# Layernorm of the 19 wide user groups moved off TensorE and PSUM onto DVE 32×32 transposes with GpSimd centring and scaling; narrow last group kept on the old path; `h_full` overlaid on `h_lo`

A Trainium2 kernel in raw Bass, reviewed for correctness before it was run.

## The reference

~~~python
import numpy as np
import jax
import jax.numpy as jnp
def _softmax(x, axis=-1):
    return jax.nn.softmax(x, axis=axis)
def _gelu(x):
    return jax.nn.gelu(x, approximate=True)
def _silu(x):
    return jax.nn.silu(x)
def _sigmoid(x):
    return jax.nn.sigmoid(x)
def _layernorm(x, axis=-1, eps=1e-05):
    m = jnp.mean(x, axis=axis, keepdims=True)
    v = jnp.var(x, axis=axis, keepdims=True)
    return (x - m) / jnp.sqrt(v + eps)
def _scatter_add(tgt, idx, src, axis=0):
    return tgt.at[idx].add(src)
def _segment_sum(src, seg, n):
    return jax.ops.segment_sum(src, seg, n)
kernel_name = 'mk_adj_resnorm_d1_adj_r2_b98219'
def setup_inputs(seed: int=0):
    np.random.seed(seed)
    _w = jnp.asarray
    def _rec_inputs():
        import jax
        import jax.numpy as jnp
        _gk = jax.random.key(seed)
        x = -8.776e-05 + 1 * jax.random.normal(jax.random.fold_in(_gk, 1), (10000, 128), jnp.float32)
        _a = jax.random.bernoulli(jax.random.fold_in(_gk, 2), 0.0016, (10000, 10000))
        _a = jnp.logical_or(_a, jnp.eye(10000, dtype=bool))
        _af = _a.astype(jnp.float32)
        _af = _af * jax.random.uniform(jax.random.fold_in(_gk, 3), (10000, 10000), jnp.float32, 0.05, 1)
        adj = _af
        return (x, adj)
    x, adj = _rec_inputs()
    def _L0_gnn_setup():
        import jax, jax.numpy as jnp
        import numpy as np
        N_USER = 10000
        N_ITEM = 10000
        HID = 128
        key = jax.random.key(seed)
        k1, k2, k3, k4, k5, k6, k7 = jax.random.split(key, 7)
        scale = 1.0 / np.sqrt(HID)
        return {'user_feat': jax.random.normal(k1, (N_USER, HID), dtype=jnp.float32), 'item_feat': jax.random.normal(k2, (N_ITEM, HID), dtype=jnp.float32), 'adj': jax.random.uniform(k3, (N_USER, N_ITEM), dtype=jnp.float32), 'W_item': jax.random.uniform(k4, (HID, HID), dtype=jnp.float32, minval=-scale, maxval=scale), 'b_item': jax.random.uniform(k5, (HID,), dtype=jnp.float32, minval=-scale, maxval=scale), 'W_user': jax.random.uniform(k6, (HID, HID), dtype=jnp.float32, minval=-scale, maxval=scale), 'b_user': jax.random.uniform(k7, (HID,), dtype=jnp.float32, minval=-scale, maxval=scale)}
    _L0_gnn_all = _L0_gnn_setup()
    _L0_gnn_in = {k: v for k, v in _L0_gnn_all.items() if k in ('item_feat', 'W_item', 'b_item', 'W_user', 'b_user')}
    del _L0_gnn_all
    return {'x': x, 'adj': adj, 'L0_gnn_item_feat': _L0_gnn_in['item_feat'], 'L0_gnn_W_item': _L0_gnn_in['W_item'], 'L0_gnn_b_item': _L0_gnn_in['b_item'], 'L0_gnn_W_user': _L0_gnn_in['W_user'], 'L0_gnn_b_user': _L0_gnn_in['b_user']}
def reference(x, adj, L0_gnn_item_feat, L0_gnn_W_item, L0_gnn_b_item, L0_gnn_W_user, L0_gnn_b_user):
    import jax
    import jax.numpy as jnp
    def _L0_gnn_ref(user_feat, item_feat, adj, W_item, b_item, W_user, b_user):
        import jax, jax.numpy as jnp
        import numpy as np
        N_USER = 10000
        N_ITEM = 10000
        HID = 128
        h = item_feat @ W_item.T + b_item
        b = user_feat @ W_user.T + b_user
        return jax.nn.relu(adj @ h + b)
    x = _layernorm(x + _L0_gnn_ref(x, L0_gnn_item_feat, adj, L0_gnn_W_item, L0_gnn_b_item, L0_gnn_W_user, L0_gnn_b_user), axis=-1)
    return x
_drawn_inputs = setup_inputs
def setup_inputs(seed=0):
    import zlib
    import numpy as np
    out = dict(_drawn_inputs(seed))
    spreads = {}
    factors = {}
    for name, (base, spread) in spreads.items():
        noise = np.random.default_rng([zlib.crc32(name.encode()), seed]).standard_normal(out[name].shape)
        drawn = base * np.exp(spread * noise) if base else spread * noise
        out[name] = jnp.asarray(drawn.astype(out[name].dtype))
    for name, factor in factors.items():
        out[name] = (out[name] * factor).astype(out[name].dtype)
    return out
~~~

## The kernel before

This version passed the check below.

~~~python
from contextlib import ExitStack
import concourse.bass as bass
from concourse import mybir
F32 = mybir.dt.float32
F32R = mybir.dt.float32r
ALU = mybir.AluOpType
ACT = mybir.ActivationFunctionType
P = 128
N_USER = 10000
N_ITEM = 10000
HID = 128
EPS = 1e-5
WIDE = 512
NARROW = N_USER % WIDE
GROUPS = N_USER // WIDE + 1
LOOP_PAIRS = (GROUPS - 4) // 2
BLOCKS = WIDE // P
FULL = N_ITEM // P
TAIL = N_ITEM - FULL * P
USER = FULL
PER_TILE = 4
TILES = (FULL + 2) // PER_TILE
LAST = TILES - 1
LAST_FULL = FULL - LAST * PER_TILE
AT_USER, AT_FULL = 1, 2
PACK_HI, PACK_LO, PACK_HI_AGAIN = 0, 32, 64
PACKS = (PACK_HI, PACK_LO, PACK_HI_AGAIN)
HALVES = ((0, 2), (2, PER_TILE))
STEPS = TILES + 1
ADJ_RING = 5
PART_RING = 4
ITEM_RING = 4
H_RING = 4
H_PS_RING = 4
LEAD = 4
WARM = 5
RELU_AT = 4
ADD_X_AT = 5
TURN_AT = 7
STATS_AT, MOMENTS_AT = 8, 9
STD_AT = 11
RSTD_AT, SHIFT_AT = 12, 13
NORM_AT = 15
LOAD_X_AT = 10
STORE_AT = 2
def later(g, n):
    return not isinstance(g, int) or g >= n
def width(g):
    return NARROW if isinstance(g, int) and g == GROUPS - 1 else WIDE
def blocks(g):
    return -(-width(g) // P)
def adj_count(g, t):
    return g * 16 * (TILES // ADJ_RING) + 16 * (t // ADJ_RING + 1)
def steps_to(g, t):
    if t < 0:
        return steps_to(g - 1, TILES + t)
    return g * STEPS + t + 2 + (1 if t == LAST else 0)
def full_chunks(t):
    return PER_TILE if t < LAST else LAST_FULL
def chunk(t, c):
    if t < LAST:
        return t * PER_TILE + c
    return USER if c == AT_USER else t * PER_TILE + c - AT_FULL
def parts(g, t):
    steps = steps_to(g, t)
    if t == LAST:
        return [(range(AT_USER, AT_FULL), steps - 1), (range(AT_FULL, PER_TILE), steps)]
    if t == 0 and not later(g, 1):
        return [(range(*HALVES[0]), steps - 1), (range(*HALVES[1]), steps)]
    return [(range(PER_TILE), steps)]
def gnn_kernel(nc, adj_t, adj_tail, x_t, adj_narrow, tail_narrow, x_narrow, item_t, weights, out):
    with ExitStack() as ctx:
        def sb(name, shape, dt=F32):
            return ctx.enter_context(nc.sbuf_tensor(name, shape, dt))
        def psum(name, shape):
            return ctx.enter_context(nc.psum_tensor(name, shape, F32))
        def sem(name):
            return ctx.enter_context(nc.semaphore(name))
        adj = sb("adj", [P, ADJ_RING, PER_TILE, WIDE])
        adj_hi = sb("adj_hi", [P, PART_RING, PER_TILE, WIDE], F32R)
        adj_lo = sb("adj_lo", [P, PART_RING, PER_TILE, WIDE], F32R)
        tail_in = sb("tail_in", [P, WIDE])
        tail_pack = sb("tail_pack", [P, WIDE], F32R)
        xg = sb("xg", [P, WIDE])
        h_hi = sb("h_hi", [P, USER + 1, HID], F32R)
        h_lo = sb("h_lo", [P, USER + 1, HID], F32R)
        h_pack = sb("h_pack", [P, HID], F32R)
        h_full = sb("h_full", [P, H_RING, PER_TILE, HID])
        items = sb("items", [P, ITEM_RING, PER_TILE * P])
        w_all = sb("w_all", [P, 2 * HID + 2])
        bias_item = sb("bias_item", [P, HID])
        eps = sb("eps", [P, 1])
        ident = sb("ident", [P, P])
        stats = sb("stats", [P, BLOCKS, 6])
        moments = sb("moments", [P, BLOCKS, 2])
        std = sb("std", [P, BLOCKS])
        rstd = sb("rstd", [P, BLOCKS])
        shift = sb("shift", [P, BLOCKS])
        items_tail = items[:, LAST % ITEM_RING, LAST_FULL * P:LAST_FULL * P + P]
        z_t = items[:, 0, :]
        normed = items[:, 1, :].rearrange("p (b n) -> p b n", b=BLOCKS)
        w_item = w_all[:, 0:HID]
        w_user = w_all[:, HID:2 * HID]
        bias_user = w_all[:, 2 * HID:2 * HID + 1]
        b_item = w_all[:, 2 * HID + 1:2 * HID + 2]
        acc = [psum(f"acc{i}", [P, 512]) for i in range(2)]
        z_ps = psum("z_ps", [P, BLOCKS, HID])
        h_ps = [psum(f"h_ps{i}", [P, PER_TILE, HID]) for i in range(H_PS_RING)]
        bias_ps = psum("bias_ps", [P, HID])
        adj_landed = [sem(f"adj_landed{i}") for i in range(ADJ_RING)]
        half_landed = sem("half_landed")
        item_landed = [sem(f"item_landed{i}") for i in range(ITEM_RING)]
        items_tail_landed = sem("items_tail_landed")
        tail_landed = sem("tail_landed")
        x_landed = sem("x_landed")
        weights_landed = sem("weights_landed")
        out_stored = sem("out_stored")
        ident_zeroed = sem("ident_zeroed")
        ident_ready = sem("ident_ready")
        items_tail_zeroed = sem("items_tail_zeroed")
        tail_in_zeroed = sem("tail_in_zeroed")
        pads_ready = sem("pads_ready")
        bias_spread = sem("bias_spread")
        bias_ready = sem("bias_ready")
        h_product = sem("h_product")
        h_full_made = sem("h_full_made")
        w_hi_made = sem("w_hi_made")
        w_lo_made = sem("w_lo_made")
        h_hi_made = sem("h_hi_made")
        h_lo_made = sem("h_lo_made")
        h_pack_made = sem("h_pack_made")
        hi_made = sem("hi_made")
        lo_made = sem("lo_made")
        tile_done = sem("tile_done")
        relu_done = sem("relu_done")
        z_added = sem("z_added")
        z_turned = sem("z_turned")
        stats_done = sem("stats_done")
        moments_done = sem("moments_done")
        std_done = sem("std_done")
        rstd_done = sem("rstd_done")
        shift_done = sem("shift_done")
        out_ready = sem("out_ready")
        block = ctx.enter_context(nc.Block())
        @block.sync
        def _(sp):
            def load_items(t):
                if t >= ITEM_RING:
                    sp.wait_ge(h_product, t - ITEM_RING + 1)
                n = full_chunks(t) * P
                sp.dma_start(items[:, t % ITEM_RING, 0:n],
                             item_t[:, t * PER_TILE * P:t * PER_TILE * P + n]).then_inc(item_landed[t % ITEM_RING], 16)
            def load_items_tail():
                sp.wait_ge(items_tail_zeroed, 1)
                for at in PACKS:
                    sp.dma_start(items_tail[:, at:at + TAIL], item_t[:, FULL * P:N_ITEM]).then_inc(items_tail_landed, 16)
            def load_adj(g, t):
                if later(g, 1) or t >= ADJ_RING:
                    sp.wait_ge(lo_made, steps_to(g, t - ADJ_RING))
                n = full_chunks(t)
                u = width(g)
                tail_rows = adj_tail[g] if u == WIDE else tail_narrow
                full_rows = adj_t[g] if u == WIDE else adj_narrow
                if t == LAST:
                    if not later(g, 1):
                        sp.wait_ge(tail_in_zeroed, 1)
                    for at in PACKS:
                        sp.dma_start(tail_in[at:at + TAIL, 0:u], tail_rows).then_inc(tail_landed, 16)
                sp.dma_start(adj[:, t % ADJ_RING, PER_TILE - n:PER_TILE, 0:u],
                             full_rows[:, t * PER_TILE:t * PER_TILE + n, :]).then_inc(adj_landed[t % ADJ_RING], 16)
            def load_first_halves():
                for (a, b), landed in zip(HALVES, (half_landed, adj_landed[0])):
                    sp.dma_start(adj[:, 0, a:b, :], adj_t[0, :, a:b, :]).then_inc(landed, 16)
            def load_x(g):
                if later(g, 1):
                    sp.wait_ge(z_added, g)
                u = width(g)
                sp.dma_start(xg[:, 0:u], x_t[g] if u == WIDE else x_narrow).then_inc(x_landed, 16)
            def store(g):
                sp.wait_ge(out_ready, g + 1)
                n = blocks(g)
                sp.dma_start(out[g, :, 0:n, :], normed[:, 0:n, :]).then_inc(out_stored, 16)
            def load_group(g):
                for t in range(TILES):
                    if t == STORE_AT and later(g, 2):
                        store(g - 2)
                    if t == LOAD_X_AT:
                        load_x(g)
                    load_adj(g, t)
            for t in range(LEAD):
                load_items(t)
            load_first_halves()
            load_items(LEAD)
            load_adj(0, 1)
            load_items(LEAD + 1)
            for t in range(2, TILES):
                if t + LEAD < TILES:
                    load_items(t + LEAD)
                if t + LEAD == LAST:
                    load_items_tail()
                if t == LOAD_X_AT:
                    load_x(0)
                load_adj(0, t)
            load_group(1)
            with sp.Fori(1, LOOP_PAIRS + 1) as i:
                load_group(2 * i)
                load_group(2 * i + 1)
            load_group(GROUPS - 2)
            load_group(GROUPS - 1)
            store(GROUPS - 2)
            store(GROUPS - 1)
            sp.wait_ge(out_stored, 16 * GROUPS)
        @block.tensor
        def _(pe):
            def warm_up():
                pe.wait_ge(ident_ready, 1)
                for b in range(WARM):
                    nc.tensor.matmul(z_ps[:, b % BLOCKS, :], ident[:, :], ident[:, :], start=True, stop=True)
            def spread_bias():
                pe.wait_ge(weights_landed, 16)
                nc.tensor.matmul(bias_ps[:, :], b_item.to_broadcast([P, P]), ident[:, :],
                                 start=True, stop=True).then_inc(bias_spread, 1)
            def project_items(t):
                pe.wait_ge(item_landed[t % ITEM_RING], 16 * (t // ITEM_RING + 1))
                if t >= H_PS_RING:
                    pe.wait_ge(h_full_made, t - H_PS_RING + 1)
                n = full_chunks(t)
                for c in range(n):
                    mm = nc.tensor.matmul(h_ps[t % H_PS_RING][:, c, :], items[:, t % ITEM_RING, c * P:c * P + P],
                                          w_item, start=True, stop=True)
                if t == LAST:
                    pe.wait_ge(items_tail_landed, 16 * len(PACKS))
                    mm = nc.tensor.matmul(h_ps[t % H_PS_RING][:, n, :], items_tail, w_item,
                                          start=True, stop=True)
                mm.then_inc(h_product, 1)
            def tile_product(g, t, parity):
                s = t % PART_RING
                u = width(g)
                into = acc[parity][:, 0:u]
                for places, steps in parts(g, t):
                    pe.wait_ge(hi_made, steps)
                    for c in places:
                        k = chunk(t, c)
                        nc.tensor.matmul(into, h_hi[:, k, :], adj_hi[:, s, c, 0:u], start=(k == 0), stop=False)
                        nc.tensor.matmul(into, h_lo[:, k, :], adj_hi[:, s, c, 0:u], start=False, stop=False)
                    pe.wait_ge(lo_made, steps)
                    if t == LAST and AT_USER in places:
                        nc.tensor.matmul(into, h_pack[:, :], tail_pack[:, 0:u], start=False, stop=False)
                    for c in places:
                        mm = nc.tensor.matmul(into, h_hi[:, chunk(t, c), :], adj_lo[:, s, c, 0:u],
                                              start=False, stop=(t == LAST and c == PER_TILE - 1))
                mm.then_inc(tile_done, 1)
            def turn_back(g):
                pe.wait_ge(z_added, g + 1)
                if later(g, 1):
                    pe.wait_ge(out_ready, g)
                for b in range(blocks(g)):
                    mm = nc.tensor.transpose(z_ps[:, b, :], z_t[:, b * P:b * P + P], ident[:, :])
                mm.then_inc(z_turned, 1)
            def group(g, parity):
                if later(g, 2):
                    pe.wait_ge(relu_done, g - 1)
                for t in range(TILES):
                    if t == TURN_AT:
                        turn_back(g - 1)
                    tile_product(g, t, parity)
            warm_up()
            spread_bias()
            for t in range(LEAD):
                project_items(t)
            for t in range(TILES):
                if t >= 1 and t + LEAD - 1 < TILES:
                    project_items(t + LEAD - 1)
                if t == LAST:
                    pe.wait_ge(w_lo_made, 1)
                    pe.wait_ge(h_pack_made, 1)
                pe.wait_ge(h_lo_made, t + 1)
                tile_product(0, t, 0)
            pe.wait_ge(pads_ready, 1)
            group(1, 1)
            with pe.Fori(1, LOOP_PAIRS + 1) as i:
                group(2 * i, 0)
                group(2 * i + 1, 1)
            group(GROUPS - 2, 0)
            group(GROUPS - 1, 1)
            turn_back(GROUPS - 1)
        @block.scalar
        def _(act):
            def split_hi(g, t):
                a, s = t % ADJ_RING, t % PART_RING
                u = width(g)
                start = 0
                if later(g, 1) or t >= PART_RING:
                    act.wait_ge(tile_done, g * TILES + t - PART_RING + 1)
                if t == LAST:
                    act.wait_ge(tail_landed, 16 * len(PACKS) * (g + 1))
                    nc.scalar.copy(tail_pack[:, 0:u], tail_in[:, 0:u])
                    act.wait_ge(x_landed, 16 * (g + 1))
                    nc.scalar.copy(adj_hi[:, s, AT_USER, 0:u], xg[:, 0:u]).then_inc(hi_made, 1)
                    start = AT_FULL
                act.wait_ge(adj_landed[a], adj_count(g, t))
                nc.scalar.copy(adj_hi[:, s, start:, 0:u], adj[:, a, start:, 0:u]).then_inc(hi_made, 1)
            def split_hi_half(half):
                a, b = HALVES[half]
                act.wait_ge(adj_landed[0] if half else half_landed, 16)
                nc.scalar.copy(adj_hi[:, 0, a:b, :], adj[:, 0, a:b, :]).then_inc(hi_made, 1)
            def split_h(t):
                n = full_chunks(t)
                act.wait_ge(h_full_made, t + 1)
                if t == LAST:
                    nc.scalar.copy(h_pack[:, :], h_full[:, t % H_RING, n, :])
                nc.scalar.copy(h_hi[:, t * PER_TILE:t * PER_TILE + n, :],
                               h_full[:, t % H_RING, 0:n, :]).then_inc(h_hi_made, 1)
            def relu(g, parity):
                act.wait_ge(tile_done, (g + 1) * TILES)
                if later(g, 1):
                    act.wait_ge(z_turned, g)
                u = width(g)
                nc.scalar.activation(z_t[:, 0:u], acc[parity][:, 0:u], ACT.Relu,
                                     bias=bias_user).then_inc(relu_done, 1)
            def deviation(g):
                act.wait_ge(moments_done, g + 1)
                nc.scalar.activation(std[:, :], moments[:, :, 1], ACT.Sqrt, bias=eps[:, 0:1]).then_inc(std_done, 1)
            def normalise(g):
                act.wait_ge(shift_done, g + 1)
                if later(g, 1):
                    act.wait_ge(out_stored, 16 * g)
                for b in range(blocks(g)):
                    ins = nc.scalar.activation(normed[:, b, :], z_ps[:, b, :], ACT.Identity,
                                               bias=shift[:, b:b + 1], scale=rstd[:, b:b + 1])
                ins.then_inc(out_ready, 1)
            def group(g, parity):
                for t in range(TILES):
                    split_hi(g, t)
                    if t == RELU_AT:
                        relu(g - 1, 1 - parity)
                    if t == STD_AT:
                        deviation(g - 1)
                    if t == NORM_AT:
                        normalise(g - 1)
            act.dma_start(w_all[:, :], weights).then_inc(weights_landed, 16)
            for t in range(LEAD - 1):
                split_h(t)
            split_hi_half(0)
            split_hi_half(1)
            for t in range(1, TILES):
                if t == LAST:
                    act.wait_ge(weights_landed, 16)
                    nc.scalar.copy(h_hi[:, USER, :], w_user).then_inc(w_hi_made, 1)
                split_hi(0, t)
                if t + LEAD - 2 < TILES:
                    split_h(t + LEAD - 2)
            act.wait_ge(pads_ready, 1)
            group(1, 1)
            with act.Fori(1, LOOP_PAIRS + 1) as i:
                group(2 * i, 0)
                group(2 * i + 1, 1)
            group(GROUPS - 2, 0)
            group(GROUPS - 1, 1)
            relu(GROUPS - 1, 1)
            deviation(GROUPS - 1)
            normalise(GROUPS - 1)
        @block.gpsimd
        def _(pool):
            nc.gpsimd.memset(ident[:, :], 0.0).then_inc(ident_zeroed, 1)
            pool.wait_ge(ident_zeroed, 1)
            nc.gpsimd.affine_select(out=ident[:, :], in_=ident[:, :], compare_op=ALU.not_equal, fill=1.0,
                                    base=0, pattern=[[-1, P]], channel_multiplier=1).then_inc(ident_ready, 1)
            for t in range(TILES):
                n = full_chunks(t)
                k = t * PER_TILE
                if t == LAST - LEAD:
                    pool.wait_ge(h_product, LAST - ITEM_RING + 1)
                    nc.gpsimd.memset(items_tail, 0.0).then_inc(items_tail_zeroed, 1)
                pool.wait_ge(h_hi_made, t + 1)
                nc.gpsimd.tensor_tensor(h_lo[:, k:k + n, :], h_full[:, t % H_RING, 0:n, :],
                                        h_hi[:, k:k + n, :].bitcast(F32), ALU.subtract).then_inc(h_lo_made, 1)
            again = slice(PACK_HI_AGAIN, PACK_HI_AGAIN + TAIL)
            pool.wait_ge(h_lo_made, TILES)
            nc.gpsimd.tensor_tensor(h_pack[again, :], h_full[again, LAST % H_RING, LAST_FULL, :],
                                    h_pack[again, :].bitcast(F32), ALU.subtract).then_inc(h_pack_made, 1)
            pool.wait_ge(h_pack_made, 1)
            pool.wait_ge(w_hi_made, 1)
            nc.gpsimd.tensor_tensor(h_lo[:, USER, :], w_user, h_hi[:, USER, :].bitcast(F32),
                                    ALU.subtract).then_inc(w_lo_made, 1)
        @block.vector
        def _(dve):
            def add_item_bias(t):
                n = full_chunks(t) + (1 if t == LAST else 0)
                s = t % H_RING
                if t >= H_RING:
                    dve.wait_ge(h_lo_made, t - H_RING + 1)
                dve.wait_ge(h_product, t + 1)
                nc.vector.tensor_tensor(h_full[:, s, 0:n, :], h_ps[t % H_PS_RING][:, 0:n, :],
                                        bias_item[:, None, :].to_broadcast([P, n, HID]),
                                        ALU.add).then_inc(h_full_made, 1)
            def split_lo(g, t):
                a, s = t % ADJ_RING, t % PART_RING
                u = width(g)
                start = 0
                if t == LAST:
                    low = slice(PACK_LO, PACK_LO + TAIL)
                    dve.wait_ge(hi_made, steps_to(g, t) - 1)
                    nc.vector.tensor_tensor(tail_pack[low, 0:u], tail_in[low, 0:u],
                                            tail_pack[low, 0:u].bitcast(F32), ALU.subtract)
                    nc.vector.tensor_tensor(adj_lo[:, s, AT_USER, 0:u], xg[:, 0:u],
                                            adj_hi[:, s, AT_USER, 0:u].bitcast(F32),
                                            ALU.subtract).then_inc(lo_made, 1)
                    start = AT_FULL
                dve.wait_ge(hi_made, steps_to(g, t))
                nc.vector.tensor_tensor(adj_lo[:, s, start:, 0:u], adj[:, a, start:, 0:u],
                                        adj_hi[:, s, start:, 0:u].bitcast(F32), ALU.subtract).then_inc(lo_made, 1)
            def split_lo_half(half):
                a, b = HALVES[half]
                dve.wait_ge(hi_made, half + 1)
                nc.vector.tensor_tensor(adj_lo[:, 0, a:b, :], adj[:, 0, a:b, :],
                                        adj_hi[:, 0, a:b, :].bitcast(F32), ALU.subtract).then_inc(lo_made, 1)
            def add_x(g):
                dve.wait_ge(relu_done, g + 1)
                u = width(g)
                nc.vector.tensor_tensor(z_t[:, 0:u], z_t[:, 0:u], xg[:, 0:u], ALU.add).then_inc(z_added, 1)
            def statistics(g):
                dve.wait_ge(z_turned, g + 1)
                for b in range(blocks(g)):
                    ins = nc.vector.bn_stats(stats[:, b, :], z_ps[:, b, :])
                ins.then_inc(stats_done, 1)
            def aggregate(g):
                if later(g, 1):
                    dve.wait_ge(out_ready, g)
                dve.wait_ge(stats_done, g + 1)
                dve.nop(nofuse=True)
                for b in range(blocks(g)):
                    ins = nc.vector.bn_aggr(moments[:, b, :], stats[:, b, :])
                ins.then_inc(moments_done, 1)
            def reciprocal(g):
                dve.wait_ge(std_done, g + 1)
                nc.vector.reciprocal(rstd[:, :], std[:, :]).then_inc(rstd_done, 1)
            def mean_shift(g):
                dve.wait_ge(rstd_done, g + 1)
                nc.vector.scalar_tensor_tensor(out=shift[:, :], in0=moments[:, :, 0], scalar=-1.0,
                                               in1=rstd[:, :], op0=ALU.mult, op1=ALU.mult).then_inc(shift_done, 1)
            def group(g):
                for t in range(TILES):
                    split_lo(g, t)
                    if t == ADD_X_AT:
                        add_x(g - 1)
                    if t == STATS_AT:
                        statistics(g - 1)
                    if t == MOMENTS_AT:
                        aggregate(g - 1)
                    if t == RSTD_AT:
                        reciprocal(g - 1)
                    if t == SHIFT_AT:
                        mean_shift(g - 1)
            nc.vector.memset(tail_in[:, :], 0.0).then_inc(tail_in_zeroed, 1)
            nc.vector.memset(eps[:, :], EPS).then_inc(pads_ready, 1)
            dve.wait_ge(bias_spread, 1)
            nc.vector.tensor_copy(bias_item[:, :], bias_ps[:, :]).then_inc(bias_ready, 1)
            dve.wait_ge(bias_ready, 1)
            for t in range(LEAD):
                add_item_bias(t)
            split_lo_half(0)
            split_lo_half(1)
            for t in range(1, TILES):
                split_lo(0, t)
                if t + LEAD - 1 < TILES:
                    add_item_bias(t + LEAD - 1)
            group(1)
            with dve.Fori(1, LOOP_PAIRS + 1) as i:
                group(2 * i)
                group(2 * i + 1)
            group(GROUPS - 2)
            group(GROUPS - 1)
            add_x(GROUPS - 1)
            statistics(GROUPS - 1)
            aggregate(GROUPS - 1)
            reciprocal(GROUPS - 1)
            mean_shift(GROUPS - 1)
def kernel(x, adj, L0_gnn_item_feat, L0_gnn_W_item, L0_gnn_b_item, L0_gnn_W_user, L0_gnn_b_user):
    import numpy as np
    import concourse.bacc as bacc
    from concourse.bass_utils import run_bass_kernel_spmd
    full = FULL * P
    wide = N_USER - NARROW
    adj, x = np.asarray(adj), np.asarray(x)
    groups = adj[:wide].reshape(GROUPS - 1, WIDE, N_ITEM)
    arrays = {
        "adj_t": np.ascontiguousarray(groups[:, :, :full].reshape(GROUPS - 1, WIDE, FULL, P).transpose(0, 3, 2, 1)),
        "adj_tail": np.ascontiguousarray(groups[:, :, full:].transpose(0, 2, 1)),
        "x_t": np.ascontiguousarray(x[:wide].reshape(GROUPS - 1, WIDE, HID).transpose(0, 2, 1)),
        "adj_narrow": np.ascontiguousarray(adj[wide:, :full].reshape(NARROW, FULL, P).transpose(2, 1, 0)),
        "tail_narrow": np.ascontiguousarray(adj[wide:, full:].T),
        "x_narrow": np.ascontiguousarray(x[wide:].T),
        "item_t": np.ascontiguousarray(np.asarray(L0_gnn_item_feat).T),
        "weights": np.concatenate([np.asarray(L0_gnn_W_item).T, np.asarray(L0_gnn_W_user).T,
                                   np.asarray(L0_gnn_b_user)[:, None], np.asarray(L0_gnn_b_item)[:, None]], axis=1),
    }
    nc = bacc.Bacc("TRN2", target_bir_lowering=False, num_devices=1)
    args = [nc.dram_tensor(n, v.shape, mybir.dt.from_np(v.dtype), kind="ExternalInput").ap() for n, v in arrays.items()]
    out = nc.dram_tensor("out", (GROUPS, P, BLOCKS, HID), F32, kind="ExternalOutput").ap()
    gnn_kernel(nc, *args, out)
    r = run_bass_kernel_spmd(nc, [arrays], core_ids=[0])
    got = r.results[0]["out"]
    return got.transpose(0, 2, 1, 3).reshape(GROUPS * WIDE, HID)[:N_USER].copy()
~~~

## The change

The change takes the per-group transposes off TensorE. For the wide groups, z is transposed in 32×32 blocks on VectorE, summed per band, gathered across quadrants by ScalarE, and centred and scaled on GpSimd. The 272-user last group keeps the PE transpose and the `bn_stats` route through its own `_last` functions. `h_full` now covers all full item chunks and shares its bytes with `h_lo`, so their low part is formed in place and the ring waits disappear.

~~~diff
--- before.py
+++ after.py
@@ -5,8 +5,11 @@
 F32R = mybir.dt.float32r
 ALU = mybir.AluOpType
 ACT = mybir.ActivationFunctionType
 P = 128
+SQ = 32
+QUADS = P // SQ
+BANDS = 512 // SQ
 N_USER = 10000
 N_ITEM = 10000
 HID = 128
 EPS = 1e-5
@@ -29,19 +32,25 @@
 STEPS = TILES + 1
 ADJ_RING = 5
 PART_RING = 4
 ITEM_RING = 4
-H_RING = 4
 H_PS_RING = 4
 LEAD = 4
 WARM = 5
 RELU_AT = 4
 ADD_X_AT = 5
-TURN_AT = 7
-STATS_AT, MOMENTS_AT = 8, 9
-STD_AT = 11
-RSTD_AT, SHIFT_AT = 12, 13
-NORM_AT = 15
+TURN_AT = 6
+SUM_AT = 7
+GATHER_SUMS_AT = 8
+TOTAL_AT = 9
+SPREAD_MEAN_AT = 10
+SQUARE_AT = 12
+SUM_SQUARES_AT = 13
+GATHER_SQUARES_AT = 14
+TOTAL_SQUARES_AT = 15
+STD_AT = 15
+RSTD_AT = 16
+SPREAD_RSTD_AT = 17
 LOAD_X_AT = 10
 STORE_AT = 2
 def later(g, n):
     return not isinstance(g, int) or g >= n
@@ -67,9 +76,9 @@
         return [(range(AT_USER, AT_FULL), steps - 1), (range(AT_FULL, PER_TILE), steps)]
     if t == 0 and not later(g, 1):
         return [(range(*HALVES[0]), steps - 1), (range(*HALVES[1]), steps)]
     return [(range(PER_TILE), steps)]
-def gnn_kernel(nc, adj_t, adj_tail, x_t, adj_narrow, tail_narrow, x_narrow, item_t, weights, out):
+def gnn_kernel(nc, adj_t, adj_tail, x_t, adj_narrow, tail_narrow, x_narrow, item_t, weights, out, out_last):
     with ExitStack() as ctx:
         def sb(name, shape, dt=F32):
             return ctx.enter_context(nc.sbuf_tensor(name, shape, dt))
         def psum(name, shape):
@@ -82,24 +91,36 @@
         tail_in = sb("tail_in", [P, WIDE])
         tail_pack = sb("tail_pack", [P, WIDE], F32R)
         xg = sb("xg", [P, WIDE])
         h_hi = sb("h_hi", [P, USER + 1, HID], F32R)
+        with nc.sbuf_tensor("h_full", [P, USER + 1, HID], F32) as h_full:
+            pass
         h_lo = sb("h_lo", [P, USER + 1, HID], F32R)
         h_pack = sb("h_pack", [P, HID], F32R)
-        h_full = sb("h_full", [P, H_RING, PER_TILE, HID])
+        h_tail = sb("h_tail", [P, HID])
         items = sb("items", [P, ITEM_RING, PER_TILE * P])
         w_all = sb("w_all", [P, 2 * HID + 2])
         bias_item = sb("bias_item", [P, HID])
         eps = sb("eps", [P, 1])
         ident = sb("ident", [P, P])
+        part = sb("part", [P, BANDS])
+        gathered = sb("gathered", [SQ, QUADS, BANDS])
+        total = sb("total", [SQ, BANDS])
+        std_32 = sb("std_32", [SQ, BANDS])
+        rstd_32 = sb("rstd_32", [SQ, BANDS])
+        minus_mean = sb("minus_mean", [P, BANDS])
+        rstd_all = sb("rstd_all", [P, BANDS])
         stats = sb("stats", [P, BLOCKS, 6])
         moments = sb("moments", [P, BLOCKS, 2])
         std = sb("std", [P, BLOCKS])
         rstd = sb("rstd", [P, BLOCKS])
         shift = sb("shift", [P, BLOCKS])
         items_tail = items[:, LAST % ITEM_RING, LAST_FULL * P:LAST_FULL * P + P]
         z_t = items[:, 0, :]
-        normed = items[:, 1, :].rearrange("p (b n) -> p b n", b=BLOCKS)
+        z_b = items[:, 1, :].rearrange("p (n j) -> p n j", j=SQ)
+        normed_last = items[:, 1, :].rearrange("p (b n) -> p b n", b=BLOCKS)
+        centred = items[:, 2, :].rearrange("p (n j) -> p n j", j=SQ)
+        squares = items[:, 3, :].rearrange("p (n j) -> p n j", j=SQ)
         w_item = w_all[:, 0:HID]
         w_user = w_all[:, HID:2 * HID]
         bias_user = w_all[:, 2 * HID:2 * HID + 1]
         b_item = w_all[:, 2 * HID + 1:2 * HID + 2]
@@ -134,8 +155,17 @@
         tile_done = sem("tile_done")
         relu_done = sem("relu_done")
         z_added = sem("z_added")
         z_turned = sem("z_turned")
+        summed = sem("summed")
+        gathered_in = sem("gathered_in")
+        totalled = sem("totalled")
+        mean_spread = sem("mean_spread")
+        centred_made = sem("centred_made")
+        squared = sem("squared")
+        std_32_done = sem("std_32_done")
+        rstd_32_done = sem("rstd_32_done")
+        rstd_spread = sem("rstd_spread")
         stats_done = sem("stats_done")
         moments_done = sem("moments_done")
         std_done = sem("std_done")
         rstd_done = sem("rstd_done")
@@ -177,10 +207,13 @@
                 u = width(g)
                 sp.dma_start(xg[:, 0:u], x_t[g] if u == WIDE else x_narrow).then_inc(x_landed, 16)
             def store(g):
                 sp.wait_ge(out_ready, g + 1)
-                n = blocks(g)
-                sp.dma_start(out[g, :, 0:n, :], normed[:, 0:n, :]).then_inc(out_stored, 16)
+                if isinstance(g, int) and g == GROUPS - 1:
+                    n = blocks(g)
+                    sp.dma_start(out_last, normed_last[:, 0:n, :]).then_inc(out_stored, 16)
+                else:
+                    sp.dma_start(out[g], items[:, 1, :]).then_inc(out_stored, 16)
             def load_group(g):
                 for t in range(TILES):
                     if t == STORE_AT and later(g, 2):
                         store(g - 2)
@@ -251,19 +284,15 @@
                                               start=False, stop=(t == LAST and c == PER_TILE - 1))
                 mm.then_inc(tile_done, 1)
             def turn_back(g):
                 pe.wait_ge(z_added, g + 1)
-                if later(g, 1):
-                    pe.wait_ge(out_ready, g)
                 for b in range(blocks(g)):
                     mm = nc.tensor.transpose(z_ps[:, b, :], z_t[:, b * P:b * P + P], ident[:, :])
                 mm.then_inc(z_turned, 1)
             def group(g, parity):
                 if later(g, 2):
                     pe.wait_ge(relu_done, g - 1)
                 for t in range(TILES):
-                    if t == TURN_AT:
-                        turn_back(g - 1)
                     tile_product(g, t, parity)
             warm_up()
             spread_bias()
             for t in range(LEAD):
@@ -307,38 +336,77 @@
             def split_h(t):
                 n = full_chunks(t)
                 act.wait_ge(h_full_made, t + 1)
                 if t == LAST:
-                    nc.scalar.copy(h_pack[:, :], h_full[:, t % H_RING, n, :])
-                nc.scalar.copy(h_hi[:, t * PER_TILE:t * PER_TILE + n, :],
-                               h_full[:, t % H_RING, 0:n, :]).then_inc(h_hi_made, 1)
+                    nc.scalar.copy(h_pack[:, :], h_tail[:, :])
+                k = t * PER_TILE
+                nc.scalar.copy(h_hi[:, k:k + n, :], h_full[:, k:k + n, :]).then_inc(h_hi_made, 1)
             def relu(g, parity):
                 act.wait_ge(tile_done, (g + 1) * TILES)
                 if later(g, 1):
                     act.wait_ge(z_turned, g)
                 u = width(g)
                 nc.scalar.activation(z_t[:, 0:u], acc[parity][:, 0:u], ACT.Relu,
                                      bias=bias_user).then_inc(relu_done, 1)
-            def deviation(g):
-                act.wait_ge(moments_done, g + 1)
+            def gather(n):
+                act.wait_ge(summed, n)
+                if later(n, 2):
+                    act.wait_ge(totalled, n - 1)
+                for q in range(QUADS):
+                    ins = nc.scalar.copy(gathered[:, q, :], part[q * SQ:q * SQ + SQ, :])
+                ins.then_inc(gathered_in, 1)
+            def spread_mean(g):
+                act.wait_ge(totalled, 2 * g + 1)
+                if later(g, 1):
+                    act.wait_ge(centred_made, g)
+                for q in range(QUADS):
+                    ins = nc.scalar.mul(minus_mean[q * SQ:q * SQ + SQ, :], total[:, :], -1.0 / HID)
+                ins.then_inc(mean_spread, 1)
+            def square(g):
+                act.wait_ge(centred_made, g + 1)
+                if later(g, 1):
+                    act.wait_ge(summed, 2 * g)
+                nc.scalar.activation(squares, centred, ACT.Square).then_inc(squared, 1)
+            def deviation_32(g):
+                act.wait_ge(totalled, 2 * g + 2)
+                if later(g, 1):
+                    act.wait_ge(rstd_32_done, g)
+                nc.scalar.activation(std_32[:, :], total[:, :], ACT.Sqrt, bias=eps[0:SQ, 0:1],
+                                     scale=1.0 / HID).then_inc(std_32_done, 1)
+            def spread_rstd(g):
+                act.wait_ge(rstd_32_done, g + 1)
+                if later(g, 1):
+                    act.wait_ge(out_ready, g)
+                for q in range(QUADS):
+                    ins = nc.scalar.copy(rstd_all[q * SQ:q * SQ + SQ, :], rstd_32[:, :])
+                ins.then_inc(rstd_spread, 1)
+            def deviation_last():
+                act.wait_ge(moments_done, 1)
                 nc.scalar.activation(std[:, :], moments[:, :, 1], ACT.Sqrt, bias=eps[:, 0:1]).then_inc(std_done, 1)
-            def normalise(g):
-                act.wait_ge(shift_done, g + 1)
-                if later(g, 1):
-                    act.wait_ge(out_stored, 16 * g)
+            def normalise_last(g):
+                act.wait_ge(shift_done, 1)
+                act.wait_ge(out_stored, 16 * g)
                 for b in range(blocks(g)):
-                    ins = nc.scalar.activation(normed[:, b, :], z_ps[:, b, :], ACT.Identity,
+                    ins = nc.scalar.activation(normed_last[:, b, :], z_ps[:, b, :], ACT.Identity,
                                                bias=shift[:, b:b + 1], scale=rstd[:, b:b + 1])
                 ins.then_inc(out_ready, 1)
             def group(g, parity):
                 for t in range(TILES):
                     split_hi(g, t)
                     if t == RELU_AT:
                         relu(g - 1, 1 - parity)
+                    if t == GATHER_SUMS_AT:
+                        gather(2 * (g - 1) + 1)
+                    if t == SPREAD_MEAN_AT:
+                        spread_mean(g - 1)
+                    if t == SQUARE_AT:
+                        square(g - 1)
+                    if t == GATHER_SQUARES_AT:
+                        gather(2 * (g - 1) + 2)
                     if t == STD_AT:
-                        deviation(g - 1)
-                    if t == NORM_AT:
-                        normalise(g - 1)
+                        deviation_32(g - 1)
+                    if t == SPREAD_RSTD_AT:
+                        spread_rstd(g - 1)
             act.dma_start(w_all[:, :], weights).then_inc(weights_landed, 16)
             for t in range(LEAD - 1):
                 split_h(t)
             split_hi_half(0)
@@ -357,10 +425,10 @@
                 group(2 * i + 1, 1)
             group(GROUPS - 2, 0)
             group(GROUPS - 1, 1)
             relu(GROUPS - 1, 1)
-            deviation(GROUPS - 1)
-            normalise(GROUPS - 1)
+            deviation_last()
+            normalise_last(GROUPS - 1)
         @block.gpsimd
         def _(pool):
             nc.gpsimd.memset(ident[:, :], 0.0).then_inc(ident_zeroed, 1)
             pool.wait_ge(ident_zeroed, 1)
@@ -372,27 +440,44 @@
                 if t == LAST - LEAD:
                     pool.wait_ge(h_product, LAST - ITEM_RING + 1)
                     nc.gpsimd.memset(items_tail, 0.0).then_inc(items_tail_zeroed, 1)
                 pool.wait_ge(h_hi_made, t + 1)
-                nc.gpsimd.tensor_tensor(h_lo[:, k:k + n, :], h_full[:, t % H_RING, 0:n, :],
+                nc.gpsimd.tensor_tensor(h_lo[:, k:k + n, :], h_full[:, k:k + n, :],
                                         h_hi[:, k:k + n, :].bitcast(F32), ALU.subtract).then_inc(h_lo_made, 1)
             again = slice(PACK_HI_AGAIN, PACK_HI_AGAIN + TAIL)
             pool.wait_ge(h_lo_made, TILES)
-            nc.gpsimd.tensor_tensor(h_pack[again, :], h_full[again, LAST % H_RING, LAST_FULL, :],
+            nc.gpsimd.tensor_tensor(h_pack[again, :], h_tail[again, :],
                                     h_pack[again, :].bitcast(F32), ALU.subtract).then_inc(h_pack_made, 1)
             pool.wait_ge(h_pack_made, 1)
             pool.wait_ge(w_hi_made, 1)
             nc.gpsimd.tensor_tensor(h_lo[:, USER, :], w_user, h_hi[:, USER, :].bitcast(F32),
                                     ALU.subtract).then_inc(w_lo_made, 1)
+            def centre_and_scale(g):
+                pool.wait_ge(z_turned, g + 1)
+                pool.wait_ge(mean_spread, g + 1)
+                if later(g, 1):
+                    pool.wait_ge(out_ready, g)
+                nc.gpsimd.tensor_tensor(centred, z_b, minus_mean[:, :, None].to_broadcast([P, BANDS, SQ]),
+                                        ALU.add).then_inc(centred_made, 1)
+                pool.wait_ge(centred_made, g + 1)
+                pool.wait_ge(rstd_spread, g + 1)
+                nc.gpsimd.tensor_tensor(z_b, centred, rstd_all[:, :, None].to_broadcast([P, BANDS, SQ]),
+                                        ALU.mult).then_inc(out_ready, 1)
+            centre_and_scale(0)
+            with pool.Fori(1, LOOP_PAIRS + 1) as i:
+                centre_and_scale(2 * i - 1)
+                centre_and_scale(2 * i)
+            centre_and_scale(GROUPS - 3)
+            centre_and_scale(GROUPS - 2)
         @block.vector
         def _(dve):
             def add_item_bias(t):
-                n = full_chunks(t) + (1 if t == LAST else 0)
-                s = t % H_RING
-                if t >= H_RING:
-                    dve.wait_ge(h_lo_made, t - H_RING + 1)
+                n = full_chunks(t)
+                k = t * PER_TILE
                 dve.wait_ge(h_product, t + 1)
-                nc.vector.tensor_tensor(h_full[:, s, 0:n, :], h_ps[t % H_PS_RING][:, 0:n, :],
+                if t == LAST:
+                    nc.vector.tensor_tensor(h_tail[:, :], h_ps[t % H_PS_RING][:, n, :], bias_item[:, :], ALU.add)
+                nc.vector.tensor_tensor(h_full[:, k:k + n, :], h_ps[t % H_PS_RING][:, 0:n, :],
                                         bias_item[:, None, :].to_broadcast([P, n, HID]),
                                         ALU.add).then_inc(h_full_made, 1)
             def split_lo(g, t):
                 a, s = t % ADJ_RING, t % PART_RING
@@ -418,41 +503,73 @@
             def add_x(g):
                 dve.wait_ge(relu_done, g + 1)
                 u = width(g)
                 nc.vector.tensor_tensor(z_t[:, 0:u], z_t[:, 0:u], xg[:, 0:u], ALU.add).then_inc(z_added, 1)
-            def statistics(g):
+            def turn(g):
+                dve.wait_ge(z_added, g + 1)
+                if later(g, 1):
+                    dve.wait_ge(out_stored, 16 * g)
+                nc.vector.transpose(items[:, 1, :], z_t).then_inc(z_turned, 1)
+            def sum_bands(g):
+                dve.wait_ge(z_turned, g + 1)
+                if later(g, 1):
+                    dve.wait_ge(gathered_in, 2 * g)
+                nc.vector.tensor_reduce(part[:, :], z_b, mybir.AxisListType.X, ALU.add).then_inc(summed, 1)
+            def sum_square_bands(g):
+                dve.wait_ge(squared, g + 1)
+                dve.wait_ge(gathered_in, 2 * g + 1)
+                nc.vector.tensor_reduce(part[:, :], squares, mybir.AxisListType.X, ALU.add).then_inc(summed, 1)
+            def total_sums(g):
+                dve.wait_ge(gathered_in, 2 * g + 1)
+                if later(g, 1):
+                    dve.wait_ge(std_32_done, g)
+                nc.vector.tensor_reduce(total[:, :], gathered[:, :, :].rearrange("p q n -> p n q"),
+                                        mybir.AxisListType.X, ALU.add).then_inc(totalled, 1)
+            def total_squares(g):
+                dve.wait_ge(gathered_in, 2 * g + 2)
+                dve.wait_ge(mean_spread, g + 1)
+                nc.vector.tensor_reduce(total[:, :], gathered[:, :, :].rearrange("p q n -> p n q"),
+                                        mybir.AxisListType.X, ALU.add).then_inc(totalled, 1)
+            def reciprocal_32(g):
+                dve.wait_ge(std_32_done, g + 1)
+                if later(g, 1):
+                    dve.wait_ge(rstd_spread, g)
+                nc.vector.reciprocal(rstd_32[:, :], std_32[:, :]).then_inc(rstd_32_done, 1)
+            def statistics_last(g):
                 dve.wait_ge(z_turned, g + 1)
                 for b in range(blocks(g)):
                     ins = nc.vector.bn_stats(stats[:, b, :], z_ps[:, b, :])
                 ins.then_inc(stats_done, 1)
-            def aggregate(g):
-                if later(g, 1):
-                    dve.wait_ge(out_ready, g)
-                dve.wait_ge(stats_done, g + 1)
+            def aggregate_last(g):
+                dve.wait_ge(stats_done, 1)
                 dve.nop(nofuse=True)
                 for b in range(blocks(g)):
                     ins = nc.vector.bn_aggr(moments[:, b, :], stats[:, b, :])
                 ins.then_inc(moments_done, 1)
-            def reciprocal(g):
-                dve.wait_ge(std_done, g + 1)
+            def reciprocal_last():
+                dve.wait_ge(std_done, 1)
                 nc.vector.reciprocal(rstd[:, :], std[:, :]).then_inc(rstd_done, 1)
-            def mean_shift(g):
-                dve.wait_ge(rstd_done, g + 1)
+            def mean_shift_last():
+                dve.wait_ge(rstd_done, 1)
                 nc.vector.scalar_tensor_tensor(out=shift[:, :], in0=moments[:, :, 0], scalar=-1.0,
                                                in1=rstd[:, :], op0=ALU.mult, op1=ALU.mult).then_inc(shift_done, 1)
             def group(g):
                 for t in range(TILES):
                     split_lo(g, t)
                     if t == ADD_X_AT:
                         add_x(g - 1)
-                    if t == STATS_AT:
-                        statistics(g - 1)
-                    if t == MOMENTS_AT:
-                        aggregate(g - 1)
+                    if t == TURN_AT:
+                        turn(g - 1)
+                    if t == SUM_AT:
+                        sum_bands(g - 1)
+                    if t == TOTAL_AT:
+                        total_sums(g - 1)
+                    if t == SUM_SQUARES_AT:
+                        sum_square_bands(g - 1)
+                    if t == TOTAL_SQUARES_AT:
+                        total_squares(g - 1)
                     if t == RSTD_AT:
-                        reciprocal(g - 1)
-                    if t == SHIFT_AT:
-                        mean_shift(g - 1)
+                        reciprocal_32(g - 1)
             nc.vector.memset(tail_in[:, :], 0.0).then_inc(tail_in_zeroed, 1)
             nc.vector.memset(eps[:, :], EPS).then_inc(pads_ready, 1)
             dve.wait_ge(bias_spread, 1)
             nc.vector.tensor_copy(bias_item[:, :], bias_ps[:, :]).then_inc(bias_ready, 1)
@@ -471,12 +588,12 @@
                 group(2 * i + 1)
             group(GROUPS - 2)
             group(GROUPS - 1)
             add_x(GROUPS - 1)
-            statistics(GROUPS - 1)
-            aggregate(GROUPS - 1)
-            reciprocal(GROUPS - 1)
-            mean_shift(GROUPS - 1)
+            statistics_last(GROUPS - 1)
+            aggregate_last(GROUPS - 1)
+            reciprocal_last()
+            mean_shift_last()
 def kernel(x, adj, L0_gnn_item_feat, L0_gnn_W_item, L0_gnn_b_item, L0_gnn_W_user, L0_gnn_b_user):
     import numpy as np
     import concourse.bacc as bacc
     from concourse.bass_utils import run_bass_kernel_spmd
@@ -496,9 +613,11 @@
                                    np.asarray(L0_gnn_b_user)[:, None], np.asarray(L0_gnn_b_item)[:, None]], axis=1),
     }
     nc = bacc.Bacc("TRN2", target_bir_lowering=False, num_devices=1)
     args = [nc.dram_tensor(n, v.shape, mybir.dt.from_np(v.dtype), kind="ExternalInput").ap() for n, v in arrays.items()]
-    out = nc.dram_tensor("out", (GROUPS, P, BLOCKS, HID), F32, kind="ExternalOutput").ap()
-    gnn_kernel(nc, *args, out)
+    out = nc.dram_tensor("out", (GROUPS - 1, P, WIDE), F32, kind="ExternalOutput").ap()
+    out_last = nc.dram_tensor("out_last", (P, blocks(GROUPS - 1), HID), F32, kind="ExternalOutput").ap()
+    gnn_kernel(nc, *args, out, out_last)
     r = run_bass_kernel_spmd(nc, [arrays], core_ids=[0])
-    got = r.results[0]["out"]
-    return got.transpose(0, 2, 1, 3).reshape(GROUPS * WIDE, HID)[:N_USER].copy()
+    got = r.results[0]["out"].reshape(GROUPS - 1, QUADS, SQ, BANDS, SQ).transpose(0, 3, 2, 1, 4)
+    last = r.results[0]["out_last"].transpose(1, 0, 2).reshape(-1, HID)[:NARROW]
+    return np.concatenate([got.reshape(wide, HID), last])
~~~

## The check

The check is the build for the chip, then a run in the instruction-level simulator with its race detector on. The run must end, and the outputs must be finite and agree with the reference within bounds. The ways it can end:

A. it passes
B. a data race: two accesses to the same memory (SBUF, PSUM or DRAM) that nothing orders, a PSUM bank conflict among them
C. a semaphore race: a wait that different increments can meet, or an increment or clear that is not ordered with a wait and can change what the wait sees
D. deadlock or hang: instructions wait on each other for ever, whether the build finds the cycle, the simulator stops, or the run times out
E. NaN or inf turns up in an output or on the way
F. wrong values: finite, but they differ from the reference by more than the check allows
G. a read of memory that was never written or still holds another tile's data, or an access out of bounds
H. the build refuses the kernel: no space, an operand or instruction that the hardware rules do not allow, or a check of the builder such as low-precision accumulation
I. the chip stops the program with an error

## The review, before the run

**Layout.** The DVE transpose gives `z_b[q*32+i, n, j]` = user `n*32+i`, feature `q*32+j`. `part` holds sums per quadrant, and `gathered` reduced over q gives the user total. The host's `transpose(0, 3, 2, 1, 4)` restores (g, n, i, q, j). This is correct.

**Wide chain, group G, run inside group G+1.**
- `z_t`: `relu` waits `z_turned` ≥ G, so the previous `turn` has read it. Safe.
- `items[:, 1, :]`: `turn` waits `out_stored` ≥ 16·G. Only one store is in flight, since store G needs `out_ready` G+1. Safe.
- `part`: `sum_bands` waits `gathered_in` ≥ 2G and `sum_square_bands` waits ≥ 2G+1. Safe.
- `gathered`: `gather(n)` waits `totalled` ≥ n−1. Safe.
- `total`: `total_sums` waits `std_32_done` ≥ G and `total_squares` waits `mean_spread` ≥ G+1. Safe.
- `minus_mean` waits `centred_made`; `rstd_all` waits `out_ready`; `std_32` and `rstd_32` each wait their own consumer. Safe.
- `centred`: the next write follows the GpSimd multiply, which waited `rstd_spread`. ACT increments that after `square`. Safe.
- `squares` waits `summed` ≥ 2G. Safe.
- First use of the item ring slots is ordered through `tile_done` ≥ 20.

**Trips.** GpSimd covers 0, then 1..16 in the loop, then 17 and 18: 19 groups. SP stores 0..15 in the loop, then 16, 17, 18 and 19.

**Semaphores with two producers.** `z_turned` gets 19 increments from DVE and one from PE. The PE one follows `z_added` ≥ 20, which follows `relu` waiting `z_turned` ≥ 19. `out_ready` gets its twentieth increment from ACT after `out_stored` ≥ 304. Both are ordered.

**Deadlock.** `store(G-1)` sits at t=2 of load group G+1. It needs `spread_rstd` at t=17 of group G, whose loads were issued earlier. There is no cycle.

**`h_full` over `h_lo`.** Both take 40448 bytes per partition and are allocated back to back. DVE writes, ACT reads (`h_full_made`), GpSimd subtracts in place (`h_hi_made`), PE reads (`h_lo_made`). This is ordered provided the allocator reuses the freed space. SBUF totals about 201 KiB, below the roughly 208 KiB the Trainium skill's SBUF page calls usable.

**Last group: least trust.** Here `width` is 272, so `blocks(19)` = 3, while `moments`, `std`, `rstd` and `shift` have `BLOCKS` = 4 columns.

`aggregate_last` writes `moments[:, b, :]` only `for b in range(blocks(g))`, so b = 0, 1, 2. `deviation_last` then reads every block: `nc.scalar.activation(std[:, :], moments[:, :, 1], ACT.Sqrt, ...)`. `mean_shift_last` likewise reads `moments[:, :, 0]`.

Before the change, the same full-width reads were harmless. `aggregate` had run for 19 wide groups and left finite old values in `moments[:, 3, :]`. Now the wide groups never touch `moments`, and `aggregate_last` is its only writer. `moments[:, 3, :]` is therefore never written in the whole run, and nothing else shares those bytes.

The simulator holds NaN there. Sqrt reads it, and NaN spreads to `std[:, 3]`, `rstd[:, 3]` and `shift[:, 3]`. `normalise_last` uses only b < 3, so the stored output would be clean. The fault is the read itself, at the very end of the run. The report could name either the unwritten read or the NaN.

The other narrow-group reads are sound. `z_t` columns 272..383, which the third PE transpose reads, hold finite values from group 18. All three `z_ps` blocks used are written, and rows past 272 are dropped on the host.

The cure is to slice `deviation_last`, `reciprocal_last` and `mean_shift_last` to 3 blocks, or to zero `moments` first.

**Numerics.** Two-pass variance in fp32 with eps inside the square root is fine.

Chances: A 0.08, B 0.04, C 0.01, D 0.02, E 0.32, F 0.02, G 0.45, H 0.05, I 0.01.

Forecast: G

## The result

The version read memory that it had not written, or went out of bounds.

~~~text
RuntimeError: Attempt to read data for sbuf tensor moments (id: 30) accessed memory that's partially uninitialized
~~~

## The repair

A later version passed the same check. Against the failing version:

~~~diff
--- before.py
+++ after.py
@@ -109,11 +109,11 @@
         rstd_32 = sb("rstd_32", [SQ, BANDS])
         minus_mean = sb("minus_mean", [P, BANDS])
         rstd_all = sb("rstd_all", [P, BANDS])
-        stats = sb("stats", [P, BLOCKS, 6])
-        moments = sb("moments", [P, BLOCKS, 2])
-        std = sb("std", [P, BLOCKS])
-        rstd = sb("rstd", [P, BLOCKS])
-        shift = sb("shift", [P, BLOCKS])
+        stats = sb("stats", [P, blocks(GROUPS - 1), 6])
+        moments = sb("moments", [P, blocks(GROUPS - 1), 2])
+        std = sb("std", [P, blocks(GROUPS - 1)])
+        rstd = sb("rstd", [P, blocks(GROUPS - 1)])
+        shift = sb("shift", [P, blocks(GROUPS - 1)])
         items_tail = items[:, LAST % ITEM_RING, LAST_FULL * P:LAST_FULL * P + P]
         z_t = items[:, 0, :]
         z_b = items[:, 1, :].rearrange("p (n j) -> p n j", j=SQ)
~~~

## Why

**The fault.** `moments` is allocated with one column pair per block of a wide group: `moments = sb("moments", [P, BLOCKS, 2])`, where `BLOCKS` is 512 / 128 = 4. After the change its only writer is `aggregate_last`, called once, with `GROUPS - 1`. That group has 10000 % 512 = 272 users, so `blocks(GROUPS - 1)` is 3. The loop `for b in range(blocks(g)):` around `nc.vector.bn_aggr(moments[:, b, :], stats[:, b, :])` fills b = 0, 1, 2 and leaves `moments[:, 3, :]` alone.

The reader is not cut down in the same way. `deviation_last` waits on `moments_done` and then runs `nc.scalar.activation(std[:, :], moments[:, :, 1], ACT.Sqrt, bias=eps[:, 0:1])`. Per partition `moments` holds 8 values, of which numbers 0 to 5 are written. The read takes 1, 3, 5 and 7, and number 7 was never written. That is the "partially uninitialized" access the tool reports on `moments`.

`mean_shift_last` also reads all four columns, through `moments[:, :, 0]`. It cannot come first: it waits on `rstd_done`, which follows `reciprocal_last`, which waits on `std_done`, which `deviation_last` raises. The semaphores are in order. The missing thing is a write, not a wait.

**Why the version before passed.** Its `aggregate(g)` ran for every group. For a wide group `blocks(g)` is 4, so the 19 wide groups had filled column 3 before the narrow group's full-width read. The value read there was stale, but written, and the narrow group's `normalise` used only three blocks. The change moved the wide groups to `part`, `gathered` and `total`, and so removed the only writes to column 3.

**The repair.** It gives `moments` the shape `[P, blocks(GROUPS - 1), 2]`. Now `moments[:, :, 1]` and `moments[:, :, 0]` name exactly the three columns that `aggregate_last` writes. This is a cure and not a mask: the access that had no writer no longer exists, and no filler value stands in for it.

`std`, `rstd` and `shift` shrink with it. They are whole-tensor operands of the same element-wise instructions, so they must have as many columns as the slices of `moments`. The line for `stats` does not bear on the fault: `statistics_last` and `aggregate_last` already index it only with b below `blocks(g)`.

Nothing else differs between the failing version and the passing one. The DVE block transpose, the GpSimd centring and scaling, the overlay of `h_full` on `h_lo`, the two-producer semaphores and the host transpose are unchanged, so they are neither the cause nor a second failure under this check.

**Not settled.** Clearing `moments` first, or slicing `deviation_last`, `reciprocal_last` and `mean_shift_last` to three columns, should also remove the unwritten read; not run. The message gives no instruction. That the read is the one in `deviation_last` follows from the waits, not from the text.

## On a chip

No harm to the output is to be expected on a chip: column 3 would go through the square root, the reciprocal and the shift as whatever bits lay there, and `normalise_last` uses `shift` and `rstd` only for b in `range(blocks(g))`, so those values reach nothing that is stored. This rests on the code; no chip run is shown.

## The review in hindsight

The review named the cause, the tensor and the letter. The deciding step was to compare the extent of the write, "so b = 0, 1, 2", with the extent of the read in `deviation_last`, and then to ask who else had ever written column 3. Its remark that before the change "the same full-width reads were harmless" explains why an expression carried over intact became a fault: its other writers had gone.

One part stayed open. The review says NaN "spreads" from `moments` to `std`, `rstd` and `shift`, and gives E a chance of 0.32. In the run the simulator stopped at the read itself, so nothing spread. The places it called sound are borne out, as far as this check goes, by the passing repair, which leaves them all as they were.

## What to carry to other kernels

When a path that served many trips is cut down to serve only the last, short one, list each buffer it keeps and compare the full extent of every read with what the remaining writers fill. A whole-tensor slice such as `[:, :, 1]` may have been valid only because earlier, wider trips had written the rest. Size the buffer by the trip that still uses it, so that whole-tensor operands and loops over blocks agree.
